# A change to a kernel

A Trainium2 kernel in Tile. Each change is traced through the code before it is run; then its result is given, and at the end why.

## The inputs

From the reference program:

~~~python
kernel_name = 'mk_gnn_resnorm_d1_gnn_r8_82d4e1'
~~~

The reference program's inputs, by name, type and shape:

~~~text
x: float32 [12500, 128]
src: int32 [200000]
dst: int32 [200000]
edge_attr_42: float32 [200000, 42]
edge_weight: float32 [200000]
node_vec: float32 [12500]
L0_gnn_w_rel1: float32 [10, 128, 128]
L0_gnn_root1: float32 [128, 128]
L0_gnn_b1: float32 [128]
L0_gnn_w_rel2: float32 [10, 128, 128]
L0_gnn_root2: float32 [128, 128]
L0_gnn_b2: float32 [128]
~~~

## The kernel

This version passes the check below. Parts that the changes do not touch are left out, as marked.

~~~python
from contextlib import ExitStack
import concourse.bass as bass
import concourse.tile as tile
from concourse import bass_isa, mybir
from concourse.bass import ds
from concourse.masks import make_identity
from concourse._compat import with_exitstack
F32 = mybir.dt.float32
BF16 = mybir.dt.bfloat16
I32 = mybir.dt.int32
AF = mybir.ActivationFunctionType
ALU = mybir.AluOpType
AX = mybir.AxisListType
PSUM = bass.MemoryType.PSUM
DRAM = bass.MemoryType.DRAM
DVE = mybir.EngineType.DVE
SP = mybir.EngineType.SP
P = 128
NREL = 10
EMB = 16
# ... lines 21 to 31 stand in the diff
BEHIND = 2
LAND = 2
DB = 8
Q = 32
L = 40
CT = 128
YB = 512
RN = 2 * YB
RT = 11
REACH = 560
SIGMAS = 4.25
BN = 2 * P
KSEEN = (3, 43)
KGAP = 44
HB = 4
# ... lines 47 to 53 stand in the diff
TOPN = (1 << 14) - 1
OFF = 80
EDGE = 2 * OFF + WN
RW = RN + EDGE
W = 128
# ... lines 59 to 62 left out
def rgcn_resnorm_kernel(ctx: ExitStack, tc: tile.TileContext, x, src, dst, attr, w_rel1, root1, b1,
                        w_rel2, root2, b2, out):
    nc = tc.nc
    N, C = x.shape
# ... lines 67 to 69 left out
    NT = -(-E // P)
    NCH = -(-NT // CT)
# ... lines 72 to 78 left out
    assert lap in starts
    NBLK = len(starts)
# ... lines 81 to 97 left out
    K0, K1 = KSEEN
    seen_from = {k: QB * (finished_in(k) + READY) for k in range(K0, K1 + 1)}
    NR = 1 + (NT - seen_from[K0]) // RT
    T0 = NT - RT * NR
    NX = T0 + RT
    ER = RT * P
    assert NR < P and 0 < T0 and NX <= 2 * CT and ER < 2048 and 2048 * LOW <= 1 << 24
    assert all(seen_from[k] < seen_from[k + 1] and starts[k + 2] - starts[k + 1] == BN for k in range(K0, K1))
    def limit_of(t):
        return starts[max((k for k in seen_from if seen_from[k] <= t), default=K0) + 1] if t >= NX else starts[KGAP + 1]
# ... lines 108 to 112 left out
        to, at = [], base
# ... lines 114 to 127 left out
    for l, (a, last) in enumerate(((0, SPLIT), (SPLIT, NR))):
# ... lines 129 to 141 left out
        if not l:
            UX = slots // P
# ... lines 144 to 146 left out
    def bounds(t):
        return max(0, t * STEP - OFF, floor_of(t)), min(N - 1, t * STEP + OFF)
# ... lines 149 to 155 left out
    const = ctx.enter_context(tc.tile_pool(name="const", bufs=1))
    dram = ctx.enter_context(tc.tile_pool(name="dram", bufs=1, space=DRAM))
    fin = ctx.enter_context(tc.tile_pool(name="fin", bufs=1))
    small = ctx.enter_context(tc.tile_pool(name="small", bufs=2))
# ... lines 160 to 169 stand in the diff
    fast = ctx.enter_context(ExitStack())
    keep = fast.enter_context(tc.tile_pool(name="keep", bufs=1))
# ... lines 172 to 179 stand in the diff
        return of[(turn_of_[kind] - 1) % len(of)]
    first_layer = ExitStack()
    ps_z = first_layer.enter_context(tc.tile_pool(name="ps_z", bufs=1, space=PSUM))
# ... lines 183 to 188 stand in the diff
    keyE = keep.tile([P, NT], F32, name="keyE")
# ... lines 190 to 196 stand in the diff
        p = chunk_rows(c)
# ... lines 198 to 215 left out
        t0 = max(0, c * CT - shift)
        p = c * CT + chunk_rows(c) - t0
        p = min(p, CT - shift if c == 0 else CT) if c < NCH - 1 else p
        pt = ps_f.tile([P, YB], F32, name="pf")
# ... lines 220 to 222 left out
        pt, t0, p = at
# ... lines 224 to 231 left out
        s_f = prep.tile([P, P], F32, name="s_f")
# ... lines 233 to 258 left out
    at = [0]
# ... lines 260 to 263 left out
    iotaP, riotaP, topP, kpP = in_bank(KW), in_bank(NREL), [in_bank(Q), in_bank(Q)], in_bank(P + 2 * L)
# ... lines 265 to 290 left out
        off = keep.tile([NCH, CT], F32, name="off")
        early(0, nc.vector.tensor_tensor(off, b_i, even, op=ALU.subtract))
# ... lines 293 to 302 left out
        early(0, nc.vector.tensor_scalar(lows, lows, float(P), None, op0=ALU.mult))
# ... lines 304 to 313 left out
        nc.vector.tensor_tensor(off, off, off, op=ALU.mult)
        nc.vector.tensor_scalar(off, off, float(OFF) ** 2 + 0.5, None, op0=ALU.is_gt)
        nc.vector.tensor_tensor(off, off, lows, op=ALU.max)
        worst = keep.tile([NCH, 1], F32, name="worst")
        nc.vector.tensor_reduce(worst, off, axis=AX.X, op=ALU.max)
        nc.vector.tensor_tensor(fl[:NCH], fl[:NCH], worst, op=ALU.max)
    limit = keep.tile([P, RT], F32, name="limit")
# ... lines 321 to 324 left out
        nc.vector.tensor_tensor(to, to, some, op=ALU.add)
    def row_limits():
        tiles = keep.tile([P, RT], F32, name="tiles")
        nc.vector.tensor_scalar(some, place, float(RT), float(T0), op0=ALU.mult, op1=ALU.add)
# ... lines 329 to 340 left out
        nc.vector.tensor_reduce(rooms[:, 0:1], tiles, axis=AX.X, op=ALU.add)
        nc.vector.tensor_tensor(tiles, tiles, tiles, op=ALU.mult)
        nc.vector.tensor_reduce(rooms[:, 1:2], tiles, axis=AX.X, op=ALU.add)
# ... lines 344 to 365 stand in the diff
    high = keep.tile([P, 1], F32, name="high")
    def tile_limits():
        u = keep.tile([P, NC2], F32, name="u")
# ... lines 369 to 373 left out
        for to, first in zip(reach_of, (low_of, high_of)):
# ... lines 375 to 381 left out
        for r, to in sections[1:]:
# ... lines 383 to 389 left out
        nc.vector.tensor_scalar(b, b, float(TOPN), None, op0=ALU.add)
        yield 1
    wsb, rsb, bsb = [], [], []
# ... lines 393 to 431 left out
        return d_i, prep.tile([P, P], F32, name="ty"), [attributes_in(c, q) for q in range(2)]
# ... lines 433 to 442 left out
        d_i, ty, _ = got
# ... lines 444 to 454 left out
        key = prep.tile([P, P], F32, name="key")
# ... lines 456 to 461 left out
        far = prep.tile([P, P], F32, name="far")
# ... lines 463 to 472 left out
        t0 = max(0, c * CT - 1)
# ... lines 474 to 476 left out
        t0, p, n = window_of(c)
# ... lines 478 to 497 left out
            pc = ps_f.tile([P, 4, P], F32, name="pf")
# ... lines 499 to 504 left out
        t0, p, n = window_of(c)
# ... lines 506 to 538 left out
        at = keys_turned(c, got, d_f)
# ... lines 540 to 552 left out
        held = [pc]
        del pc
        at = weights_turned(c, held)
        yield LAND
        weights_out(c, at)
    def block(k):
        n0, n = ranges[-1][k]
        return n0, n, [(t, min(P, n - t * P)) for t in range(-(-n // P))]
    def rows_dma(sb, dr, k, store):
        n0, n, _ = block(k)
        full = n // P
        pairs = []
        if full:
            pairs.append((sb[:, :full], dr[n0:n0 + full * P, :].rearrange("(t p) c -> p t c", p=P)))
        if n % P:
            pairs.append((sb[:n % P, full], dr[n0 + full * P:n0 + n, :]))
        for a, b in pairs:
            nc.sync.dma_start(b, a) if store else nc.sync.dma_start(a, b)
    zero = const.tile([P, YB], F32, name="zero")
    home = [prep]
    hbs = {}
    def rows_in(k):
        if home[0] is prep:
# ... lines 576 to 583 stand in the diff
        return xb
    def features_in(k, l, xb):
        n0, n, subs = block(k)
# ... lines 587 to 591 left out
        pt = ps_f.tile([P, YB], F32, name="pf")
# ... lines 593 to 597 left out
        n0, n, subs = block(k)
        po = ps_f.tile([P, YB], F32, name="pf")
# ... lines 600 to 602 left out
    def shifted(po, k, l):
        n = block(k)[1]
        tail = {NBLK - 1: "e", NBLK - 2: "d"}.get(k, "")
        a = fin.tile([P, P if tail else 3 * P], F32, name="a" + tail)
        nc.scalar.activation(a[:, :n], po[:, :n], AF.Identity if l else AF.Relu, bias=bsb[l])
        return a
    def block_rows(a, k, l):
        n0, n, subs = block(k)
        pr = ps_f.tile([P, 4, C], F32, name="pf")
# ... lines 612 to 615 left out
            hb = home[0].tile([P, 2, C], F32, name="hb")
# ... lines 617 to 620 left out
    def spans(k):
        n = block(k)[1]
        return [(p, slice(a, b)) for p, a, b in ((P, 0, n // P), (n % P, n // P, -(-n // P))) if p and b > a]
    def normed(k, xb, pr, held=None):
# ... lines 625 to 627 left out
        _, n, subs = block(k)
# ... lines 629 to 637 left out
        o = held[1] if held else home[0].tile([P, 3, C], F32, name="o")
        for t, h in subs:
            nc.vector.tensor_scalar(o[:h, t, :], v[:h, t, :], mv[:h, t, 0:1], rstd[:h, t:t + 1],
# ... lines 641 to 664 stand in the diff
            po = ps_f.tile([P, YB], F32, name="pf")
        for r in range(NREL):
            nc.tensor.matmul(po[:, :n], wsb[l][:, r, :], sums[:, r], start=(r == 0), stop=(w is None and r == NREL - 1))
        if w is not None:
            nc.tensor.matmul(po[:, :n], w, f[:, :n], start=False, stop=True)
        return po
# ... lines 671 to 681 stand in the diff
        if ring:
            laps = [lap_of_tile(t0 + j) * RN for j in range(n)]
            lims = [(lo - a, hi - a) for (lo, hi), a in zip(lims, laps)]
            assert all(hi + WN <= RW for _, hi in lims)
        vals = nc.values_load_multi_w_load_instructions(
            row, engines=[DVE], min_val=min(a for a, _ in lims), max_val=max(b for _, b in lims),
# ... lines 688 to 702 stand in the diff
        def at(self, t, f):
            self.due.append((t, f))
        def run(self, t):
            while True:
                now = [d for d in self.due if d[0] <= t]
                if not now:
                    return
                for d in now:
                    self.due.remove(d)
                    d[1](t)
        def job(self, t, g, unit):
            def step(t):
                wait = next(g, None)
# ... lines 716 to 737 stand in the diff
            if k not in fTs:
# ... lines 739 to 752 stand in the diff
                yb = yb_ if u else next_of("zp", fixed)
                nc.tensor.matmul(yb[:h, :m], fin_a[k][:, b * P:b * P + h], wsb[1][:, r:r + m // C, :], start=True, stop=True)
# ... lines 755 to 820 stand in the diff
                todo.at(t + (w + 1) * u, turned_kept)
        unkept = []
        def kept_rows(_=None):
            if unkept:
                unkept.pop()()
        fin_a = {}
# ... lines 827 to 832 stand in the diff
        jobs.job(80 * QB, tile_limits(), 2 * QB)
# ... lines 834 to 840 stand in the diff
                jobs.at(max(0, a // QB - 14) * QB, lambda t, m=m, e=min(b, m + G): shifted_rows(m, e, limit_of(m)))
# ... lines 842 to 851 stand in the diff
        fixed = [ps_z.tile([P, YB], F32, name=f"zp{i}") for i in range(4)]
# ... lines 853 to 859 stand in the diff
            if p < NPT:
# ... lines 861 to 867 stand in the diff
                if turn:
                    slot = [GQ - (1 if plain else 2) - a for a in slot]
                for j in range(n):
                    i = t0 + j
                    idx = idxE[:, i:i + 1]
# ... lines 873 to 879 stand in the diff
                fTs[NBLK - 1] = features_in(NBLK - 1, 0, xbs[NBLK - 1])
            def products(g, oh, slot, a, b):
                n = parts[p][1]
                for j in range(a, min(b, n)):
# ... lines 884 to 893 stand in the diff
                if q < 0:
                    return
                t0, n = parts[q]
# ... lines 897 to 899 left out
                if not a and t0 % G == 0:
                    m = min(G, NT - t0)
                    offs = offsets(row[:, t0 % CT:t0 % CT + m], t0, m, bounds)
# ... lines 903 to 913 stand in the diff
                    return
                while done < NBLK and t0 + n >= done_after(done):
                    finish(done, t)
                    done += 1
# ... lines 918 to 923 stand in the diff
            else:
                jobs.run(t)
                sums(0, QB)
                if p < NPT:
                    products(*made, 0, QB)
            made = None
            todo.run(t)
        todo.run(END)
        assert not jobs.due
    if NCH > 1:
# ... lines 934 to 940 stand in the diff
    got = types_in(0)
# ... lines 942 to 957 left out
    comp = fast.enter_context(tc.tile_pool(name="comp", bufs=1))
    home[0] = comp
    ps_y = fast.enter_context(tc.tile_pool(name="ps_y", bufs=1, space=PSUM))
    banks = [ps_y.tile([P, YB], F32, name=f"zy{i}") for i in range(3)]
# ... lines 962 to 964 left out
    idxB = comp.tile([P, NT2], I32, name="idxB")
    keyB = comp.tile([P, NT2], F32, name="keyB")
    wB = comp.tile([P, NT2], F32, name="wB")
    rowB = comp.tile([1, NT2], I32, name="rowB")
# ... lines 969 to 977 stand in the diff
        EW = P + ER
# ... lines 979 to 992 stand in the diff
        for to, a, o in ((Si, src, 0), (A[:, P:], CN, 0), (K, KD, L)):
            whole = NR - 1 if to is Si else NR
            for r, n in ((0, NR // 16 * 16), (NR // 16 * 16, whole - NR // 16 * 16)):
                nc.sync.dma_start(to[r:r + n], bass.AP(a.tensor, a.offset + o + (T0 + r * RT) * P, [[ER, n], [1, ER]]))
# ... lines 997 to 1003 stand in the diff
        nc.vector.tensor_scalar(tri, columns, place, None, op0=ALU.is_gt)
        for r, _ in sections[1:]:
# ... lines 1006 to 1017 left out
            pt = ps_f.tile([P, YB], F32, name="pf")
# ... lines 1019 to 1026 left out
        before = mask[:NR, :ER].bitcast(F32)
# ... lines 1028 to 1044 left out
        po = ps_f.tile([P, YB], F32, name="pf")
        nc.tensor.matmul(po[:NR, :3], tri[:NR, :NR], f[:NR, :3], start=True, stop=True)
        nc.vector.scalar_tensor_tensor(before, before, float(LOW), K, op0=ALU.mult, op1=ALU.add)
# ... lines 1048 to 1063 left out
        for s in range(11):
# ... lines 1065 to 1076 left out
            for to, a in ((d1, d0), (A, A)):
                if near:
                    nc.vector.copy_predicated(to[:, l - m:KW - m], gl[:, l:KW], a[:, l:KW])
                nc.vector.copy_predicated(to[:, c - m:EW - m], go[:, c - KW:], a[:, c:])
# ... lines 1081 to 1087 stand in the diff
            nc.vector.tensor_scalar(q, t, -1.0, high[:NR], op0=ALU.mult, op1=ALU.add)
            nc.vector.scalar_tensor_tensor(v[:, a:b], d0[:, a:b], 0.5, q, op0=ALU.is_gt, op1=ALU.mult)
# ... lines 1090 to 1096 left out
        hots = [t[:, :EW].rearrange("r (c t) -> r c t", t=P) for t in (X, Y)]
        both = bass.AP(A.tensor, A.offset, [A.ap[0], [far, 2], [1, EW]])
# ... lines 1099 to 1110 left out
            pp = ps_f.tile([P, YB], F32, name="pf")
# ... lines 1112 to 1121 left out
        for _ in head:
# ... lines 1123 to 1127 left out
    def listed(c):
# ... lines 1129 to 1132 left out
        s_f = comp.tile([P, P], F32, name="bs_f")
# ... lines 1134 to 1136 left out
        dn = comp.tile([P, P], F32, name="dn")
        nc.vector.tensor_scalar(si[:p], li[:p], 7, None, op0=ALU.arith_shift_right)
        nc.vector.tensor_scalar(s_f[:p], si[:p], float(N - 1), float(NREL), op0=ALU.min, op1=ALU.mult)
# ... lines 1140 to 1146 stand in the diff
        b = comp.tile([P, 4], F32, name="bB")
        bi = comp.tile([P, 1], I32, name="biB")
# ... lines 1149 to 1159 left out
        key = comp.tile([P, P], F32, name="keyb")
# ... lines 1161 to 1163 left out
        pk = ps_f.tile([P, YB], F32, name="pf")
# ... lines 1165 to 1179 left out
        pw = ps_f.tile([P, YB], F32, name="pf")
# ... lines 1181 to 1185 left out
        pf = ps_f.tile([P, YB], F32, name="pf")
# ... lines 1187 to 1190 left out
    def layer_2():
# ... lines 1192 to 1223 left out
        plain = len(bunches)
        bunches += order
        NB = len(bunches)
        issued = [0]
        for _, _, n, _ in bunches:
            issued.append(issued[-1] + n)
        NG = issued[-1]
        def reach(b):
            second, t0, n, w = b
# ... lines 1233 to 1235 left out
        cuts = list(range(0, N, BN)) + [a for a in range(0, N, P) if abs(a - edge) < BN]
        cuts = sorted(set(cuts))
        ranges.append([(a, b - a) for a, b in zip(cuts, cuts[1:] + [N])])
# ... lines 1239 to 1299 stand in the diff
            normed(k, xbs.pop(k), pr, (next_of("v", vs), next_of("o", os_)))
            rows_in_turn(j + 3)
# ... lines 1302 to 1309 stand in the diff
        def flag_loaded():
# ... lines 1311 to 1314 left out
        gs, ohs, zps, offs = {}, {}, {}, {}
        used_ = {}
# ... lines 1317 to 1334 stand in the diff
                assert not second or {t0 // P, (t0 + n - 1) // P} <= ready
# ... lines 1336 to 1344 stand in the diff
                second, t0, n, w = bunches[p]
                oh = ohs.pop(p)
                zps[p] = zp = next_of("zp", banks)
                for j in range(n):
                    if made % GQ == 0:
                        g = next_of("g", gathers)
                        turn = used_[id(g)] = 1 - used_.get(id(g), 1)
                    at = GQ - 1 - made % GQ if turn else made % GQ
# ... lines 1353 to 1361 stand in the diff
                    nc.tensor.matmul(zp[:, j * w:(j + 1) * w], g[:, at * C:(at + 1) * C], oh[:, j * w:(j + 1) * w],
                                     start=True, stop=True)
                i = issued[p + 1]
            if flag is None and i >= NG - 28 * QB:
                assert not jobs.due
                flagged()
                flag = i
# ... lines 1369 to 1378 stand in the diff
                    t = t0 + j
                    if (second, t) not in offs:
# ... lines 1381 to 1387 left out
                        offs = {k: v for k, v in offs.items() if k[0] and (k[1] >= UX) != (t >= UX)}
                        offs.update({(second, t + d): v for d, v in enumerate(vals)})
                    s = acc2[:, ds(offs[second, t], w)]
                    nc.vector.tensor_tensor(s, s, zps[q][:, j * w:(j + 1) * w], op=ALU.add)
# ... lines 1392 to 1398 stand in the diff
        return flag_value[0]
# ... lines 1400 to 1402 left out
    gp = ctx.enter_context(tc.tile_pool(name="gp", bufs=2))
# ... lines 1404 to 1458 left out
        oh = gp.tile([P, W], BF16, name="gohb")
        nc.vector.tensor_scalar(oh, iota, d, None, op0=ALU.is_equal)
# ... lines 1461 to 1511 left out
        oh = gp.tile([P, W], F32, name="gohf")
        nc.vector.tensor_scalar(oh, iota, d, None, op0=ALU.is_equal)
        pc = gps.tile([P, W], F32, name="gpc")
        nc.tensor.matmul(pc, ms, oh, start=True, stop=True)
# ... lines 1516 to 1531 left out
def kernel(**inputs):
# ... lines 1533 to 1539 left out
    for name in _INS:
        a = _np.ascontiguousarray(inputs[name])
        arrays[f"in_{name}_dram"] = a
        args.append(nc.dram_tensor(f"in_{name}_dram", a.shape, _mybir.dt.from_np(a.dtype), kind="ExternalInput").ap())
    shape = _np.shape(inputs["x"])
    args.append(nc.dram_tensor("out_0_dram", shape, _mybir.dt.float32, kind="ExternalOutput").ap())
# ... lines 1546 to 1549 left out
~~~

## The check

Each version is built for the chip and then run in the instruction-level simulator with its race detector on. The run must end, and the outputs must be finite and agree with the reference within bounds. A version can fail by a data race, a semaphore race, a deadlock, NaN or inf, wrong values, a read of memory that it has not written, or a refusal by the build. The simulator fills memory that was never written with NaN and refuses most reads of bytes that still belong to an earlier tile. Tile gives a tile its slot at its first write; tiles of one tag take their slots in the order in which the code first writes them, while other ready work may be reordered; a deadlock over slots is found when the kernel is built. The race detector takes semaphore waits and drains, with what follows from them, as order. Queue order serves between TensorE's matmuls and transposes, except in the row-tile case below; on another engine it does not order a compute instruction's write after an earlier compute instruction's read, whatever the distance. It also counts as data races, when nothing orders them, two engines on one PSUM bank and 32-partition quadrant, reads included; two matmuls from different row tiles of one tiling mode into one bank and quadrant; and two Pool instructions in which different Q7 cores both read or both write the same 16 partitions, the cores being counted from each operand's start partition. A wait on an engine's compute instruction covers its earlier compute instructions. Most reads of SBUF or PSUM bytes last written under another tensor's name are refused, padding included.

## Change 1, to the kernel above

~~~diff
--- before.py
+++ after.py
@@ -21,11 +21,13 @@
 RS = 32
 WN = 12
 KW = NREL * WN
+KY = KW + WN
+NS = NREL + 1
 WMAX = 120
 G = 16
 QB = 4
 GB = 6
-OB = 7
+OB = 4
 GQ = 8
 GB2 = 8
 AHEAD = 1
@@ -47,7 +49,7 @@
 SPLIT = 64
 LEAD = 40
 LAST = 40
-READY = 7
+READY = 8
 NEAR = 4
 GAPW = 112
 LOW = 1 << 13
@@ -160,10 +162,9 @@
     ps_f = ctx.enter_context(tc.tile_pool(name="ps_f", bufs=2, space=PSUM))
     hD = dram.tile([N, C], F32, name="hD")
     hT = dram.tile([C, N], F32, name="hT")
-    XH = dram.tile([2 * N, 2 * C], F32, name="XH")
-    YD = dram.tile([(N + 1) * NREL, C], F32, name="YD")
-    by_node = YD.rearrange("(n r) c -> n (r c)", r=NREL)
-    SD = dram.tile([C, NREL, N], F32, name="SD")
+    TB = dram.tile([N + N * NREL, 2 * C], F32, name="TB")
+    halves = TB.rearrange("m (h c) -> (m h) c", h=2)
+    by_node = TB[N:].rearrange("(n r) k -> n r k", r=NREL)
     KD = dram.tile([1, L + NT * P + L], F32, name="KD")
     CN = dram.tile([1, NT * P], F32, name="CN")
     counts = dram.tile([RS, NPAD], F32, name="counts")
@@ -172,8 +173,7 @@
     rows_ = fast.enter_context(tc.tile_pool(name="rows", bufs=2))
     lasting = fast.enter_context(tc.tile_pool(name="lasting", bufs=1))
     gathers = [lasting.tile([P, GQ * C], F32, name=f"g{i}") for i in range(GB)]
-    hots_ = [lasting.tile([P, YB], F32, name=f"oh{i}") for i in range(OB)]
-    staged = [lasting.tile([P, HB * C], F32, name=f"ys{i}") for i in range(2)]
+    hots_ = [lasting.tile([P, QB * KY], F32, name=f"oh{i}") for i in range(OB)]
     turn_of_ = {"g": 0, "oh": 0, "ys": 0}
     def next_of(kind, of):
         turn_of_[kind] += 1
@@ -183,6 +183,8 @@
     ps_c = first_layer.enter_context(tc.tile_pool(name="ps_c", bufs=1, space=PSUM))
     prep = first_layer.enter_context(tc.tile_pool(name="prep", bufs=1))
     eqp = first_layer.enter_context(tc.tile_pool(name="eqp", bufs=2))
+    staged = [gathers[-1][:, i * HB * C:(i + 1) * HB * C] for i in range(2)]
+    staged += [prep.tile([P, HB * C], F32, name=f"ys{i}") for i in range(2)]
     ident = const.tile([P, P], F32, name="ident")
     make_identity(nc, ident)
     idxE = keep.tile([P, NT], I32, name="idxE")
@@ -190,7 +192,8 @@
     wE = keep.tile([P, NT], F32, name="wE")
     moved = keep.tile([P, 2 * G], I32, name="moved")
     movedf = keep.tile([P, 2 * G], F32, name="movedf")
-    cc = keep.tile([P, 2, NREL, RW], F32, name="cc")
+    cc = keep.tile([P, NS, RW], F32, name="cc")
+    acc2 = keep.tile([P, N + W], F32, name="acc2")
     def chunk_rows(c):
         return min(CT, NT - c * CT)
     def rows_from(to, a, c, left, n):
@@ -344,22 +347,31 @@
         nc.vector.scalar_tensor_tensor(rooms[:, 1:2], rooms[:, 1:2], -1 / P, rooms[:, 0:1], op0=ALU.mult, op1=ALU.add)
         nc.vector.tensor_scalar(rooms[:, 1:2], rooms[:, 1:2], SIGMAS ** 2, None, op0=ALU.mult)
         yield 1
-    def shifted_rows(a, b, limit):
-        nc.vector.tensor_scalar(moved[:, :b - a], idxE[:, a:b], limit - 0.5, float(N), op0=ALU.is_lt, op1=ALU.mult)
-        nc.vector.tensor_tensor(idxE[:, a:b], idxE[:, a:b], moved[:, :b - a], op=ALU.add)
-    def by_relation(a, b, limit=None):
+    def relations_of(a, b):
         m, f = moved[:, :b - a], movedf[:, :b - a]
-        idx, key = idxE[:, a:b], keyE[:, a:b]
-        nc.vector.tensor_scalar(f, key, 0.0, float(KW - 1), op0=ALU.max, op1=ALU.min)
+        nc.vector.tensor_scalar(f, keyE[:, a:b], 0.0, float(KW - 1), op0=ALU.max, op1=ALU.min)
         nc.vector.tensor_scalar(m, f, 171.0, None, op0=ALU.mult)
         nc.vector.tensor_scalar(m, m, 11, None, op0=ALU.arith_shift_right)
+        return m, f, idxE[:, a:b]
+    def shifted_rows(a, b, limit):
+        m, f, idx = relations_of(a, b)
+        nc.vector.scalar_tensor_tensor(m, idx, float(NREL - 1), m, op0=ALU.mult, op1=ALU.add)
+        nc.vector.tensor_scalar(f, idx, limit - 0.5, None, op0=ALU.is_lt)
+        nc.vector.scalar_tensor_tensor(m, m, float(N), f, op0=ALU.add, op1=ALU.mult)
+        nc.vector.tensor_tensor(idx, idx, m, op=ALU.add)
+    def by_relation(a, b, limit=None):
+        m, f, idx = relations_of(a, b)
+        key = keyE[:, a:b]
         nc.vector.scalar_tensor_tensor(key, m, -float(WN), key, op0=ALU.mult, op1=ALU.add)
-        nc.vector.scalar_tensor_tensor(m, idx, float(NREL), m, op0=ALU.mult, op1=ALU.add)
         if limit is None:
-            nc.vector.tensor_scalar(idx, m, float(NREL), None, op0=ALU.add)
+            nc.vector.scalar_tensor_tensor(m, idx, float(NREL), m, op0=ALU.mult, op1=ALU.add)
+            nc.vector.tensor_scalar(idx, m, 2.0, float(2 * N + 1), op0=ALU.mult, op1=ALU.add)
         else:
+            nc.vector.scalar_tensor_tensor(m, idx, float(NREL - 1), m, op0=ALU.mult, op1=ALU.add)
             nc.vector.tensor_scalar(f, idx, limit - 0.5, None, op0=ALU.is_lt)
-            nc.vector.scalar_tensor_tensor(idx, m, float(NREL), f, op0=ALU.add, op1=ALU.mult)
+            nc.vector.scalar_tensor_tensor(m, m, float(N), f, op0=ALU.add, op1=ALU.mult)
+            nc.vector.tensor_tensor(m, idx, m, op=ALU.add)
+            nc.vector.tensor_scalar(idx, m, 2.0, 1.0, op0=ALU.mult, op1=ALU.add)
     NC2 = -(-NT2 // P)
     reach_of = [keep.tile([P, NC2], F32, name=f"reach{i}") for i in range(2)]
     first_of = keep.tile([P, 1], F32, name="first_of")
@@ -576,8 +588,7 @@
             if k == NBLK - 1:
                 xb = fin.tile([P, 1, C], F32, name="xbe")
             else:
-                hbs[k] = prep.tile([P, 2, 2 * C], F32, name=f"hb{k % 2}")
-                xb = hbs[k][:, :, :C]
+                xb = prep.tile([P, 2, C], F32, name=f"xb{k % 2}")
         else:
             xb = home[0].tile([P, 3, C], F32, name="xb")
         rows_dma(xb, x, k, False)
@@ -641,24 +652,18 @@
                                     op0=ALU.subtract, op1=ALU.mult)
         rows_dma(o, out, k, True)
     HELD = "clamped to a node on the chip"
-    def cleared(l, k, h):
+    def cleared(k, h):
         n0, n, _ = block(k)
         o = n0 % RN
-        H = NREL // 2
-        nc.scalar.activation(cc[:, l, h * H:(h + 1) * H, o:o + n], zero[:, None, :n].to_broadcast([P, H, n]), AF.Copy)
-    def sums_stored(k):
-        n0, n, _ = block(k)
-        o = n0 % RN
-        nc.sync.dma_start(SD[:, :, n0:n0 + n], cc[:, 1, :, o:o + n])
-    def has_sums(k):
-        return starts[k + 1] > bounds(NX)[0] if k + 1 < NBLK else True
-    first_sum = starts[min(k for k in range(NBLK) if has_sums(k))]
+        r = slice(0, NS // 2) if not h else slice(NS // 2, NS)
+        m = r.stop - r.start
+        nc.scalar.activation(cc[:, r, o:o + n], zero[:, None, :n].to_broadcast([P, m, n]), AF.Copy)
     def lap_of_tile(t):
         return max(0, t * STEP - OFF) // RN
-    def lap_begun(ls):
-        nc.scalar.activation(cc[:, ls, :, :EDGE], cc[:, ls, :, RN:], AF.Copy)
-    def edge_cleared(ls):
-        nc.vector.memset(cc[:, ls, :, RN:], 0.0)
+    def lap_begun():
+        nc.scalar.activation(cc[:, :, :EDGE], cc[:, :, RN:], AF.Copy)
+    def edge_cleared():
+        nc.vector.memset(cc[:, :, RN:], 0.0)
     def projected(k, l, sums, w=None, f=None, po=None):
         n = block(k)[1]
         if po is None:
@@ -671,11 +676,14 @@
     def gathered(g, j, table, idx, n):
         nc.gpsimd.indirect_dma_start(out=g[:, j * C:(j + n) * C], out_offset=None, in_=table,
                                      in_offset=bass.IndirectOffsetOnAxis(ap=idx, axis=0))
-    def hots(keys, weights, cols, n, m):
+    def hots(keys, weights, cols, n, m, nodes=False):
         oh = next_of("oh", hots_)
         for j in range(n):
             nc.vector.tensor_scalar(oh[:, j * m:(j + 1) * m], cols[:, :m], keys[:, j:j + 1], weights[:, j:j + 1],
                                     op0=ALU.is_equal, op1=ALU.mult)
+        if nodes:
+            nc.vector.tensor_reduce(oh[:, QB * KW:QB * KW + n * WN].rearrange("p (t n) -> p t n", n=WN),
+                                    oh[:, :n * KW].rearrange("p (t r n) -> p t n r", r=NREL, n=WN), axis=AX.X, op=ALU.add)
         return oh
     def offsets(row, t0, n, limits, ring=True):
         lims = [limits(t0 + j) for j in range(n)]
@@ -688,15 +696,9 @@
             skip_runtime_bounds_check_because="clamped to these nodes on the chip")[1]
         return [nc.s_assert_within(v, a, b, skip_runtime_bounds_check_because="clamped to these nodes on the chip")
                 for v, (a, b) in zip(vals, lims)]
-    def sum_into(ls, zp, at, off, w):
-        m = NREL * w
-        if ls.stop - ls.start == 2:
-            s = cc[:, :, :, ds(off, w)]
-            z = zp[:, at:at + 2 * m].rearrange("c (l r n) -> c l r n", r=NREL, n=w)
-        else:
-            s = cc[:, ls.start, :, ds(off, w)]
-            z = zp[:, at:at + m].rearrange("c (r n) -> c r n", n=w)
-        nc.vector.tensor_tensor(s, s, z, op=ALU.add)
+    def sum_into(m, zp, at, off, w):
+        s = cc[:, :m, ds(off, w)]
+        nc.vector.tensor_tensor(s, s, zp[:, at:at + m * w].rearrange("c (r n) -> c r n", n=w), op=ALU.add)
     class Later:
         def __init__(self):
             self.due = []
@@ -716,22 +718,26 @@
                 if wait is not None:
                     self.at(t + wait * unit, step)
             self.at(t, step)
-    ALL, ONE, TWO = slice(0, 2), slice(0, 1), slice(1, 2)
     END = 1 << 30
     def table_rows(a):
         n = min(2 * YB, N - a)
         h = n // P * P
-        nc.scalar.dma_start(XH[a:a + n, :C], x[a:a + n, :])
+        nc.scalar.dma_start(TB[a:a + n, :C], x[a:a + n, :])
         if h:
-            nc.scalar.dma_start(XH[a:a + h, C:].rearrange("(t p) c -> p t c", p=P),
+            nc.scalar.dma_start(TB[a:a + h, C:].rearrange("(t p) c -> p t c", p=P),
                                 zero[:, None, :C].to_broadcast([P, h // P, C]))
         if n - h:
-            nc.scalar.dma_start(XH[a + h:a + n, C:], zero[:n - h, :C])
+            nc.scalar.dma_start(TB[a + h:a + n, C:], zero[:n - h, :C])
     def layer_1():
         todo = Later()
         done = 0
         zps, ohs, xbs, fTs = {}, {}, {}, {}
         offs, row = None, None
+        def copies(k):
+            n0, _, subs = block(k)
+            for b, h in subs:
+                a = n0 + b * P
+                nc.sync.dma_start(by_node[a:a + h, :, :C], xbs[k][:h, b, None, :].to_broadcast([h, NREL, C]))
         def finish(k, t):
             if k < NBLK - 2:
                 todo.run(END)
@@ -739,14 +745,21 @@
                 xbs[k] = rows_in(k)
                 fTs[k] = features_in(k, 0, xbs[k])
             u = QB if t < NT else 0
-            o = block(k)[0] % RN
-            po = [projected(k, 0, cc[:, 0, :, o:o + block(k)[1]], rsb[0], fTs[k])]
-            both = has_sums(k)
+            v = u // 2
+            n0, n, subs = block(k)
+            o = n0 % RN
+            po = [projected(k, 0, cc[:, :NREL, o:o + n], rsb[0], fTs[k])]
             reused = starts[k] + RN < N
             assert not reused or t + 7 * u <= (starts[k] + RN - OFF - WN) // STEP
             def rows_copied(_):
-                a = po.pop()
-                fin_a[k] = shifted(a, k, 0)
+                fin_a[k] = shifted(po.pop(), k, 0)
+            def root_part(_):
+                pn = ps_f.tile([P, YB], F32, name="pf")
+                nc.tensor.matmul(pn[:, :n], rsb[1], fin_a[k][:, :n], start=True, stop=True)
+                po.append(pn)
+            def root_kept(_):
+                nc.vector.scalar_tensor_tensor(acc2[:, n0:n0 + n], po.pop()[:, :n], bsb[1], cc[:, NREL, o:o + n],
+                                               op0=ALU.add, op1=ALU.add)
             def projected_rows(b, h, r):
                 kept_rows()
                 m = min(HB, NREL - r) * C
@@ -755,66 +768,42 @@
                 unkept.append(lambda: projected_kept(yb, b, h, r))
             def projected_kept(yb, b, h, r):
                 ys = next_of("ys", staged)
-                m = min(HB, NREL - r) * C
-                nc.scalar.activation(ys[:h, :m], yb[:h, :m], AF.Copy)
-                n0 = block(k)[0] + 1 + b * P
-                nc.sync.dma_start(by_node[n0:n0 + h, r * C:r * C + m], ys[:h, :m])
+                m = min(HB, NREL - r)
+                nc.scalar.activation(ys[:h, :m * C], yb[:h, :m * C], AF.Copy)
+                a = n0 + b * P
+                nc.sync.dma_start(by_node[a:a + h, r:r + m, C:], ys[:h, :m * C].rearrange("p (r c) -> p r c", c=C))
                 if (b, r) == groups[-1][::2]:
                     fin_a.pop(k)
-            def rows_out(_):
-                a = fin_a[k]
-                pr = ps_f.tile([P, 4, C], F32, name="pf")
-                n0, n, subs = block(k)
-                for i, h in subs:
-                    nc.tensor.transpose(pr[:h, i, :], a[:, i * P:i * P + h], ident)
-                po.append(pr)
-            def rows_kept(_):
-                pr = po.pop()
-                hb = hbs.pop(k)
-                for p, s in spans(k):
-                    nc.scalar.activation(hb[:p, s, C:], pr[:p, s], AF.Copy)
-                rows_dma(hb, XH[N:], k, True)
-            def features_kept(_):
-                n0, n, _ = block(k)
-                nc.sync.dma_start(hT[:, n0:n0 + n], fin_a[k][:, :n])
-            groups = [(b, h, r) for b, h in block(k)[2] for r in range(0, NREL, HB)]
-            todo.at(t + u, rows_copied)
-            if k <= K1:
-                todo.at(t + 2 * u, rows_out)
-                todo.at(t + 3 * u, rows_kept)
-            else:
-                hbs.pop(k, None)
-            todo.at(t + 2 * u, features_kept)
+            groups = [(b, h, r) for b, h in subs for r in range(0, NREL, HB)]
+            todo.at(t + v, rows_copied)
             for j, (b, h, r) in enumerate(groups):
-                i = 2 + j if k <= K1 else 1 + j
-                todo.at(t + i * u, lambda _, b=b, h=h, r=r: projected_rows(b, h, r))
-            todo.at(t + (i + 1) * u, kept_rows)
+                todo.at(t + (2 + j) * v, lambda _, b=b, h=h, r=r: projected_rows(b, h, r))
+                if j == 1:
+                    todo.at(t + 3 * v, root_part)
+                    todo.at(t + 4 * v, root_kept)
+            todo.at(t + (3 + j) * v, kept_rows)
             if reused:
-                todo.at(t + 2 * u, lambda t: cleared(0, k, 0))
-                todo.at(t + 3 * u, lambda t: cleared(0, k, 1))
-            if both:
-                todo.at(t + u, lambda _: sums_stored(k))
+                todo.at(t + 4 * u, lambda t: cleared(k, 0))
+                todo.at(t + 5 * u, lambda t: cleared(k, 1))
             if k == NBLK - 1:
                 todo.run(t)
                 todo.run(END)
-            if both and reused:
-                w = 5
-                todo.at(t + w * u, lambda t: cleared(1, k, 0))
-                todo.at(t + (w + 1) * u, lambda t: cleared(1, k, 1))
             if k + 1 < NBLK - 1:
                 def fetch(t):
                     xbs[k + 1] = rows_in(k + 1)
                 def turn(t):
-                    n0, n, subs = block(k + 1)
+                    subs = block(k + 1)[2]
                     pt = ps_f.tile([P, YB], F32, name="pf")
                     for i, h in subs:
                         nc.tensor.transpose(pt[:, i * P:i * P + h], xbs[k + 1][:h, i, :], ident[:h, :h])
                     po.append(pt)
                 def turned_kept(t):
-                    n0, n, subs = block(k + 1)
+                    n = block(k + 1)[1]
                     pt = po.pop()
                     fTs[k + 1] = fin.tile([P, 3 * P], F32, name="fT")
                     nc.scalar.activation(fTs[k + 1][:, :n], pt[:, :n], AF.Copy)
+                    if k + 1 <= K1:
+                        copies(k + 1)
                 todo.at(t + u, fetch)
                 w = 2 if k == NBLK - 3 else 5
                 todo.at(t + w * u, turn)
@@ -827,6 +816,7 @@
         yb_ = ps_z.tile([P, YB], F32, name="yb")
         xbs[0] = rows_in(0)
         fTs[0] = features_in(0, 0, xbs[0])
+        copies(0)
         jobs = Later()
         for c in range(1, NCH):
             jobs.job(max(0, (c - 1) * CP - 3) * QB, prepared(c), QB)
@@ -834,7 +824,6 @@
         jobs.job(180 * QB, row_limits(), 2 * QB)
         for n, a in enumerate(range(0, N, 2 * YB)):
             jobs.at((1 + n * 5 // 2) * QB, lambda t, a=a: table_rows(a))
-        jobs.at(0, lambda t: nc.scalar.dma_start(YD[:NREL], zero[:NREL, :C]))
         cuts = sorted({NX, NT, *(t for t in seen_from.values() if t > NX)})
         for a, b in zip(cuts, cuts[1:]):
             for m in range(a, b, G):
@@ -842,10 +831,10 @@
         jobs.at(90 * QB, lambda t: by_relation(T0, NX, limit_of(T0)))
         for n, a in enumerate(range(0, T0, 2 * G)):
             jobs.at((92 + 2 * n) * QB, lambda t, a=a: by_relation(a, min(T0, a + 2 * G)))
-        for i, a in enumerate(range(0, NREL * RW, YB)):
+        for i, a in enumerate(range(0, RW, YB)):
             def wipe(t, a=a):
-                m = min(YB, NREL * RW - a)
-                nc.scalar.activation(cc[:, 1].rearrange("p r n -> p (r n)")[:, a:a + m], zero[:, :m], AF.Copy)
+                m = min(YB, RW - a)
+                nc.scalar.activation(cc[:, NREL, a:a + m], zero[:, :m], AF.Copy)
             jobs.at((2 + i) * QB, wipe)
         used = {}
         turn_of_["zp"] = 0
@@ -853,7 +842,7 @@
         for p in range(-AHEAD, NPT + BEHIND):
             if p + AHEAD < NPT:
                 t0, n = parts[p + AHEAD]
-                ohs[p + AHEAD] = hots(keyE[:, t0:t0 + n], wE[:, t0:t0 + n], iotaP, n, KW)
+                ohs[p + AHEAD] = hots(keyE[:, t0:t0 + n], wE[:, t0:t0 + n], iotaP, n, KW, t0 + n > NX)
             if p < 0:
                 continue
             t = p * QB
@@ -861,7 +850,7 @@
                 t0, n = parts[p]
                 plain = t0 + n <= NX
                 if not plain or p % 2 == 0:
-                    g = next_of("g", gathers if plain else gathers[:NEAR])
+                    g = next_of("g", gathers[:-1] if plain else gathers[:NEAR])
                 if not plain or p % 2 == 0:
                     turn = used[id(g)] = 1 - used.get(id(g), 1)
                 slot = [p % 2 * QB + j if plain else 2 * j for j in range(n)]
@@ -873,7 +862,7 @@
                     if i < NX:
                         gathered(g, slot[j], x, idx, 1)
                     else:
-                        gathered(g, slot[j], XH[:N + limit_of(i)], idx, 2)
+                        gathered(g, slot[j], TB[:N + NREL * limit_of(i)], idx, 2)
                 made = (g, ohs.pop(p), slot)
             if p == NPT - CP // 4:
                 xbs[NBLK - 1] = rows_in(NBLK - 1)
@@ -884,10 +873,13 @@
                     i = parts[p][0] + j
                     if j % 2 == 0:
                         zps[p, j // 2] = next_of("zp", fixed)
-                    zp, o = zps[p, j // 2], j % 2 * 2 * KW
-                    for l in (0, 1) if i >= NX else (0,):
-                        nc.tensor.matmul(zp[:, o + l * KW:o + (l + 1) * KW], g[:, (slot[j] + l) * C:(slot[j] + l + 1) * C],
-                                         oh[:, j * KW:(j + 1) * KW], start=True, stop=True)
+                    zp, o = zps[p, j // 2], j % 2 * KY
+                    nc.tensor.matmul(zp[:, o:o + KW], g[:, slot[j] * C:(slot[j] + 1) * C], oh[:, j * KW:(j + 1) * KW],
+                                     start=True, stop=True)
+                    if i >= NX:
+                        a = QB * KW + j * WN
+                        nc.tensor.matmul(zp[:, o + KW:o + KY], g[:, (slot[j] + 1) * C:(slot[j] + 2) * C], oh[:, a:a + WN],
+                                         start=True, stop=True)
             def sums(a, b):
                 nonlocal done, offs, row
                 q = p - BEHIND
@@ -903,11 +895,10 @@
                 for j in range(a, min(b, n)):
                     i = t0 + j
                     if i and lap_of_tile(i) > lap_of_tile(i - 1):
-                        ls = ALL if i >= NX else ONE
-                        lap_begun(ls)
+                        lap_begun()
                         if lap_of_tile(i) * RN < lap:
-                            todo.at(t + 3 * QB, lambda _, ls=ls: edge_cleared(ls))
-                    sum_into(ALL if i >= NX else ONE, zps[q, j // 2], j % 2 * 2 * KW, offs[i % G], WN)
+                            todo.at(t + 3 * QB, lambda _: edge_cleared())
+                    sum_into(NS if i >= NX else NREL, zps[q, j // 2], j % 2 * KY, offs[i % G], WN)
                     if j % 2 or j == n - 1:
                         del zps[q, j // 2]
                 if b < QB:
@@ -918,6 +909,7 @@
             if p < NPT - 1:
                 sums(0, 2)
                 products(*made, 0, 2)
+                todo.run(t - QB // 2)
                 jobs.run(t)
                 sums(2, QB)
                 products(*made, 2, QB)
@@ -934,7 +926,7 @@
         sources(1)
     nc.vector.memset(zero, 0.0)
     nc.sync.dma_start(CN[:, E:], zero[:1, :HALF])
-    flat = cc[:, 0].rearrange("p r n -> p (r n)")
+    flat = cc[:, :NREL].rearrange("p r n -> p (r n)")
     for a in range(0, NREL * RW, YB):
         m = min(NREL * RW - a, YB)
         nc.scalar.activation(flat[:, a:a + m], zero[:, :m], AF.Copy)
@@ -969,9 +961,8 @@
     mask = ps_m.tile([P, 3 * YB], I32, name="go")
     iotaM = mask[:, P + ER - KW:P + ER].bitcast(F32)
     nc.vector.tensor_copy(iotaM, columns[:, :KW])
-    every = cc.rearrange("p l r n -> p (l r n)")
-    FIRST = 2 * NREL * RW - N - W
-    acc2 = every[:, FIRST:]
+    every = cc.rearrange("p r n -> p (r n)")
+    FIRST = NS * RW
     packed = comp.tile([P, -(-NT2 // P), 2 * P], F32, name="packed")
     edge = STEP * (T0 + RT * SPLIT)
     def brought_together(ready, first):
@@ -979,14 +970,14 @@
         spans_ = {}
         at = 0
         for name, m in (("A", EW), ("X", EW), ("Y", EW), ("K", ER), ("S", ER), ("V", ER)):
-            spans_[name] = flat[:NR, at:at + m]
+            spans_[name] = every[:NR, at:at + m]
             at += m
         A, X, Y, K, S, V = (spans_[n] for n in "AXYKSV")
         Z = comp.tile([P, P], F32, name="Z")[:NR]
         Si = S.bitcast(I32)
-        skip = flat[:NR, at:at + ER // 2].bitcast(BF16)
-        turn = flat[:, at + ER // 2:at + ER].bitcast(BF16)
-        below = flat[:, EW + P:EW + P + ER // 2].bitcast(BF16)
+        skip = every[:NR, at:at + ER // 2].bitcast(BF16)
+        turn = every[:, at + ER // 2:at + ER].bitcast(BF16)
+        below = every[:, EW + P:EW + P + ER // 2].bitcast(BF16)
         at += ER
         real = E - (NT - RT) * P
         nc.vector.memset(Si[:, real:], -1)
@@ -997,7 +988,7 @@
             if whole < NR:
                 nc.sync.dma_start(to[whole:NR, :real], bass.AP(a.tensor, a.offset + o + (NT - RT) * P, [[ER, 1], [1, real]]))
         tri = comp.tile([P, P], F32, name="tri")
-        assert at <= FIRST - 4 * BN
+        assert at <= FIRST - 10 * BN
         yield 1
         nc.vector.memset(below, 1.0)
         nc.vector.tensor_scalar(below[:, :P], columns, place, None, op0=ALU.is_ge)
@@ -1081,7 +1072,7 @@
             d0, d1 = d1, d0
             yield 1
         far = 3 * EW
-        v = flat[:NR, far:far + EW]
+        v = every[:NR, far:far + EW]
         for a, b, t in ((0, KW, gl[:, :KW]), (KW, EW, go)):
             q = t.bitcast(F32)
             nc.vector.tensor_scalar(t, d0[:, a:b], LOW - 1, None, op0=ALU.bitwise_and)
@@ -1140,7 +1131,8 @@
         nc.vector.tensor_copy(ki[:p], lk[:p])
         nc.vector.tensor_scalar(si[:p], ki[:p], 15, None, op0=ALU.bitwise_and)
         nc.vector.tensor_tensor(s_f[:p], s_f[:p], si[:p], op=ALU.subtract)
-        nc.vector.tensor_scalar(s_f[:p], s_f[:p], NREL + 15.0, NREL * N + NREL - 1.0, op0=ALU.add, op1=ALU.min)
+        nc.vector.tensor_scalar(s_f[:p], s_f[:p], 2.0, 2.0 * (N + 15) + 1.0, op0=ALU.mult, op1=ALU.add)
+        nc.vector.tensor_scalar(s_f[:p], s_f[:p], 2.0 * (N + N * NREL) - 1.0, None, op0=ALU.min)
         ps = ps_f.tile([P, YB], F32, name="pf")
         nc.tensor.transpose(ps[:, :p], s_f[:p], ident[:p, :p])
         nc.vector.tensor_scalar(si[:p], ki[:p], 4, None, op0=ALU.arith_shift_right)
@@ -1239,61 +1231,20 @@
         NB2 = len(cuts)
         touching = [[p for p, (lo, hi) in enumerate(reaches) if lo < a + n and hi > a] for a, n in ranges[-1]]
         done_at = [1 + max(t) for t in touching]
-        first_at = [min(t) for t in touching]
-        AH, BE = 3, 2
+        AH, BE = 1, 2
         todo, jobs = Later(), Later()
         finals = sorted(range(NB2), key=lambda k: (done_at[k], k))
-        heavy = [k for k in finals if block(k)[0] + block(k)[1] > first_sum]
-        opening = issued[plain - AH]
-        due_at = [issued[max(0, first_at[k] - AH - 2)] for k in range(NB2)]
-        for j, k in enumerate(heavy):
-            due_at[k] = min(due_at[k], opening + 12 * j - 12)
-        begin = sorted(range(NB2), key=lambda k: (due_at[k], k))
-        xs = [comp.tile([P, 2, C], F32, name=f"x{i}") for i in range(3)]
-        vs = [every[:, FIRST - 4 * BN:FIRST - 3 * BN].rearrange("p (t c) -> p t c", c=C)]
-        os_ = [comp.tile([P, 2, C], F32, name=f"o{i}") for i in range(2)]
-        hs = [every[:, FIRST - (i + 1) * BN:FIRST - i * BN] for i in range(3)]
-        held = [every[:, i * NREL * BN:(i + 1) * NREL * BN].rearrange("p (r n) -> p r n", r=NREL) for i in range(2)]
-        turn_of_.update(x=0, v=0, o=0, h=0, sd=0)
-        xbs, fTs, sds = {}, {}, {}
-        whole, alone = set(), []
-        def features_in_turn(j):
-            if j < NB2:
-                k = begin[j]
-                n0, n, _ = block(k)
-                fTs[k] = next_of("h", hs)
-                nc.sync.dma_start(fTs[k][:, :n], hT[:, n0:n0 + n])
-        def begun(j):
-            k = begin[j]
-            n0, n, _ = block(k)
-            po = ps_f.tile([P, YB], F32, name="pf")
-            nc.tensor.matmul(po[:, :n], rsb[1], fTs.pop(k)[:, :n], start=True, stop=True)
-            nc.scalar.activation(acc2[:, n0:n0 + n], po[:, :n], AF.Identity, bias=bsb[1])
-            features_in_turn(j + 3)
+        spare = [every[:, FIRST - (i + 1) * BN:FIRST - i * BN].rearrange("p (t c) -> p t c", c=C) for i in range(6)]
+        xs, os_, vs = spare[:3], spare[3:5], spare[5:]
+        turn_of_.update(x=0, v=0, o=0)
+        xbs = {}
         def rows_in_turn(j):
             if j < NB2:
                 xbs[finals[j]] = next_of("x", xs)
                 rows_dma(xbs[finals[j]], x, finals[j], False)
-        def seen_in(j):
-            if j < len(heavy):
-                k = heavy[j]
-                n0, n, _ = block(k)
-                sds[k] = next_of("sd", held)
-                nc.sync.dma_start(sds[k][:, :, :n], SD[:, :, n0:n0 + n])
-        def seen(j, i):
-            k = heavy[j]
-            n0, n, _ = block(k)
-            assert k in begin[:begins]
-            po = projected(k, 1, sds.pop(k)[:, :, :n], po=alone[0])
-            seen_in(j + 2)
-            def added(_):
-                nc.vector.tensor_tensor(acc2[:, n0:n0 + n], acc2[:, n0:n0 + n], po[:, :n], op=ALU.add)
-                whole.add(k)
-            todo.at(i + 3, added)
         def finish(j):
             k = finals[j]
             n0, n, subs = block(k)
-            assert k in whole or k not in heavy
             pr = ps_f.tile([P, 4, C], F32, name="pf")
             for b, h in subs:
                 nc.tensor.transpose(pr[:h, b, :], acc2[:, n0 + b * P:n0 + b * P + h], ident)
@@ -1302,8 +1253,6 @@
         rowP = comp.tile([1, 2 * CT], I32, name="rowP")
         for c in range(2):
             nc.sync.dma_start(rowP[:, c * CT:(c + 1) * CT], b_i[c:c + 1, :])
-        for j in range(3):
-            features_in_turn(j)
         for j in range(3):
             rows_in_turn(j)
         nc.vector.memset(acc2[:, N:], 0.0)
@@ -1317,18 +1266,14 @@
         ready = set()
         wanted = list(dict.fromkeys(c for second, t0, n, _ in bunches if second for c in (t0 // P, (t0 + n - 1) // P)))
         jobs.job(0, brought_together(ready, wanted), QB)
-        made = i = ended = begins = 0
-        opened = None
+        made = i = ended = 0
         for p in range(-AH, NB + BE):
             if p == plain - AH:
                 assert wanted[0] in ready
                 masking.close()
                 ps_n = fast.enter_context(tc.tile_pool(name="ps_n", bufs=1, space=PSUM))
-                banks[:] = [next_of("zp", banks) for _ in banks] + [ps_n.tile([P, YB], F32, name=f"zq{j}") for j in range(2)]
+                banks[:] = [next_of("zp", banks) for _ in banks] + [ps_n.tile([P, YB], F32, name=f"zq{j}") for j in range(3)]
                 turn_of_["zp"] = 0
-                alone.append(ps_n.tile([P, YB], F32, name="alone"))
-                for j in range(len(heavy)):
-                    todo.at(i + 6 + 12 * j, lambda i, j=j: seen(j, i))
             if p + AH < NB:
                 second, t0, n, w = bunches[p + AH]
                 keys, weights = (keyB, wB) if second else (keyE, wE)
@@ -1336,9 +1281,6 @@
                 ohs[p + AH] = hots(keys[:, t0:t0 + n], weights[:, t0:t0 + n], columns, n, w)
             if p == -AH:
                 jobs.run(0)
-            while begins < NB2 and due_at[begin[begins]] <= i:
-                begun(begins)
-                begins += 1
             if p < 0:
                 continue
             if p < NB:
@@ -1353,9 +1295,9 @@
                     made += 1
                     t = t0 + j
                     if second:
-                        gathered(g, at, YD[:, :], idxB[:, t:t + 1], 1)
+                        gathered(g, at, halves[:, :], idxB[:, t:t + 1], 1)
                     else:
-                        gathered(g, at, YD[:NREL * (limit_of(t) + 1), :] if t >= T0 else YD[:, :], idxE[:, t:t + 1], 1)
+                        gathered(g, at, halves[:2 * (N + NREL * limit_of(t)), :] if t >= T0 else halves[:, :], idxE[:, t:t + 1], 1)
                     gs[j] = g, at
                 for j in range(n):
                     g, at = gs.pop(j)
@@ -1369,10 +1311,6 @@
             elif flag is not None and not flag_value and i >= flag + 20 * QB:
                 flag_value.append(flag_loaded())
             jobs.run(i)
-            if opened is None and wanted[0] in ready:
-                opened = i
-                for j in range(2):
-                    seen_in(j)
             for q in [q for q in sorted(zps) if q <= p - (1 if p >= NB - 4 else BE)]:
                 second, t0, n, w = bunches[q]
                 for j in range(n):
@@ -1392,7 +1330,7 @@
                 del zps[q]
             todo.run(i)
             summed_to = min(zps, default=min(p + 1, NB))
-            while ended < NB2 and done_at[finals[ended]] <= summed_to and (finals[ended] in whole or finals[ended] not in heavy):
+            while ended < NB2 and done_at[finals[ended]] <= summed_to:
                 finish(ended)
                 ended += 1
         assert not jobs.due and not todo.due and ended == NB2
~~~

### Trace

1. The hunks, in order.
- Constants: KY=132 and NS=11 are new; OB goes 7 to 4 and READY 7 to 8.
- DRAM: `TB` [N+10N, 2C] replaces XH, YD and SD, with views `halves` and `by_node`.
- `hots_` are 528 wide. `staged` becomes two halves of `gathers[-1]` plus two prep tiles. `cc` is [P,11,RW], and `acc2` is a tile of its own in keep.
- `relations_of`, `shifted_rows`, `by_relation`: new index formulas.
- `rows_in`: xb0/xb1 replace hb0/hb1.
- `cleared`, `lap_begun`, `edge_cleared`, `sum_into` take the one `cc`.
- `hots` gains a reduction; `products` gains a 12-column matmul.
- `copies`, `root_part`, `root_kept` are added; `rows_out`, `rows_kept`, `features_kept`, `sums_stored` go. A half-step `todo.run` is added.
- Layer 2: `every` and FIRST are re-cut, `listed` indices change, AH goes 3 to 1, the root and SD passes go, and ps_n holds three banks.

2. Row arithmetic. `TB` row N+10n+r holds x_n in its first half and the projected row in its second. In `shifted_rows`, m = 9*idx + r, f = (idx < limit), m = (m+N)*f, idx += m. A seen node gives N+10*idx+r; an unseen one stays idx, whose second half `table_rows` zeroes. In `by_relation` without a limit, 2*(10*idx+r)+2N+1 is the second half in `halves`. With a limit, an unseen node gives 2*idx+1, the zero half. `listed` formerly gave 10n-code+10+15 with one leading block of ten rows; now it is 2*(10n-code+N+15)+1, the same relation 15-code. Values stay below 2^24, the exact range the Trainium skill states for VectorE's fp32 arithmetic.

3. Are both halves of a seen row written before its gather? `copies(0)` precedes the loop. `copies(k+1)` runs in `turned_kept` at t+6u, or at the flush `todo.run(END)` in the next `finish`, for k+1 <= 43. The limit for t >= NX is at most starts[44], so blocks 0..43 suffice. Projections run at t+4, 6, ..., 14, and `kept_rows` at t+16, four steps after `finish`. `seen_from` allows eight. The DRAM writes therefore precede the gather in code, and its `TB[:N + NREL * limit_of(i)]` overlaps them, so Tile orders them. Rows beyond the limit stay outside that slice.

4. The `po` list is a stack; can a callback pop the wrong tile? `Later.run` goes in insertion order. `rows_copied` (t+2) pops the projection, `root_part` (t+6) pushes, `root_kept` (t+8) pops, and `turn` (t+20, or t+8 when k = NBLK-3) pushes. In the t+8 tie `root_kept` was inserted first. With u=0 insertion order is the intended order. `fin_a.pop(k)` comes with the last group; `root_part` comes at j=1 and every block has at least three groups. This closes.

5. Two `pf` slots: does the root tile add a holder that can deadlock? It lives across one `jobs.run`, between `todo.run(t - QB // 2)` and the closing `todo.run(t)`. The projection is popped at t+2 and the transposes come at t+20, so `finish` holds one at a time. The removed `rows_out`/`rows_kept` pair likewise spanned one `jobs.run`.

6. Second-layer sums. `hots` fills columns 0..479; the reduction writes 480..527, its input being p, t, n, r reduced over r. The tile is 528 wide. In a bank, tile pairs take columns 0..131 and 132..263. The relation products use 120, the node product 12. Each matmul has start=True and no column accumulates, so clearing written-bits harms nothing: the Trainium skill says `first_mm` clears bits, not data. `sum_into` reads 132 columns for i >= NX, else 120.

7. Is plane 10 of `cc` written before its reads? The wipes cover RW=1196 at t=8, 12, 16: columns 0..511, 512..1023, 1024..1195. The first `lap_begun` needs t*STEP >= 1104 and the first `root_kept` needs block 0 of 256 nodes finished. NR < 128 and NX <= 256 bound NT near 1650, and N exceeds 44 blocks of 256, so STEP is about 7 or more; the exact value stands in omitted lines. At such steps both reads fall after t=16. `root_kept` at t+8 precedes `cleared` at t+16 and t+20, and every block writes its `acc2` columns. The tail `acc2[:, N:]` keeps its memset.

8. Space. Old FIRST = 23920-N-128 had to leave 10240+1024, so N <= 12528. New `cc` is 52,624 bytes and `acc2` at most 50,624, together 103,248 against 95,680: +7,568. `hots_` go from 14,336 to 8,448 (-5,888), lasting stages drop 4,096, prep gains 4,096 and loses 2,048. The net is -368 or lower. The new assertion: at = 3*1536+4*1408 = 10240 <= 13156-2560 = 10596. Spare buffers start at 13156-1536 = 11620, clear of the spans.

9. `staged` on `gathers[-1]`: layer 1 gathers use `gathers[:-1]` or the first four, and each half is 512 of 1024 columns. Layer 2 reuses it under one tensor, tracked. PSUM in layer 2: 3 zy + 2 pf + 3 mask banks, then 3 zq after masking closes, 8 each time.

10. `shifted_rows` now reads `keyE`, where only `idxE` was needed about 14 steps ahead. Is it written by then? `prepared(c)` starts at step (c-1)*CP-3, while the shift for that chunk's tiles runs about 14 steps before they are used. If CP is 32, some 16 to 21 steps are available. `keys_turned` precedes `weights_turned`, but the yields between stand in omitted lines, so the margin stays open without a printed contradiction.

11. Layer 2 order. The root is in `acc2` before any bunch adds to it. AH=1 asks for `ready` chunks later than before, and four `hots_` serve one bunch ahead. `finish` waits only on `done_at`, since the seen sums were folded in by `root_kept`. x, v and o come from three, one and two separate spare regions of `every`.

12. Weighing: indices, buffer order, space and banks close on printed lines. The riskiest new access is the early `keyE` read of step 10, where only the job start in `jobs.job(max(0, (c - 1) * CP - 3) * QB, ...)` speaks for it. The riskiest one that closes is the double-width `TB` gather, by READY = 8 against four steps. The forecast is a pass.

Verdict before the run: it passes the check (chance of passing: 71 in 100).

### Result

The version read memory that it had not written, or went out of bounds.

~~~text
RuntimeError: Attempt to read data for sbuf tensor keyE_114 (id: 20) accessed memory that's partially uninitialized
~~~

## Trying a fix

Step 10 left this open: `keyE_114` is its `keyE`. It measured the lead from each tile, but `jobs.at` takes `a`, the start of the whole cut, so later tiles are read earlier still. A repair must time each `m` after its key, before its gather.

~~~diff
--- before.py
+++ after.py
@@ -827,6 +827,6 @@
         cuts = sorted({NX, NT, *(t for t in seen_from.values() if t > NX)})
         for a, b in zip(cuts, cuts[1:]):
-            for m in range(a, b, G):
-                jobs.at(max(0, a // QB - 14) * QB, lambda t, m=m, e=min(b, m + G): shifted_rows(m, e, limit_of(m)))
+            for m in range(a, b, QB):
+                jobs.at(max(0, m // QB - 1) * QB, lambda t, m=m, e=min(b, m + QB): shifted_rows(m, e, limit_of(m)))
         jobs.at(90 * QB, lambda t: by_relation(T0, NX, limit_of(T0)))
         for n, a in enumerate(range(0, T0, 2 * G)):
~~~

Each group of at most four tiles is shifted one step before its first gather. `hots` needs the last tile's key at the next step's start at the latest, and the key likely comes some steps before the weights. The gather still follows the shift in code. No tile is added, and the cuts keep each limit constant. The risk is a second fault in layer 2 that this one hid. Chance of passing: 80 in 100.

The patched version passed the check.

The run confirms that the later shift, timed group by group, cures the fault: every key is now written before `shifted_rows` reads it. The patch changes the start, the lead and the group size together, so the run does not show whether timing by `m` with the old lead of 14 steps would have been enough. That the key comes some steps before the weights is a guess at left-out lines. The patch gives up lead, one step in place of 14 or more, and queues more, smaller groups. The patched version was not run on a chip.

## Why change 1 failed

The rule, from the check, is that a version can fail by a read of memory that it has not written. Before the change the early schedule was harmless, because `shifted_rows` took only `idxE`, `limit` and `N`. A chip would be harmed: an early key gives a wrong relation `m`, hence row N+10·idx+r with a wrong r, and nothing printed recomputes it.

The trace in hindsight. Step 10 reached the right read and the right question, then went wrong: "the shift for that chunk's tiles runs about 14 steps before they are used". The printed line says `a // QB - 14`, with `m` used only inside the lambda. With CP at 32, as the step supposes, a chunk's job starts 35 steps before its first tile, from chunk 2 on. A slice 84 tiles or more past the cut's start is read at least 35 steps before its use, so a chunk starting there may not even have begun. Whether a cut is that long rests on left-out lines. A shorter lead can fail too, since the key comes only some yields after the job starts. The step's "16 to 21 steps" took the lead for about 14 everywhere and falls with it.

Step 3 checked only the first layer's `TB[:N + NREL * limit_of(i)]`. Layer 2 gathers over `halves[:, :]`, which includes first halves of the `by_node` rows of nodes from `starts[K1 + 1]` on, where `copies` never runs. The patched version leaves them unwritten too and passed, so that was no fault under this check.

To carry over. When a change adds a read to a job that was queued early, compare the time expression of that job, variable by variable, with the time at which the newly read columns are written, at the slice where the margin is smallest, which is often the last one of a long range.
